# A change to a kernel

A Trainium2 kernel in raw Bass. Each change is traced through the code before it is run; then its result is given, and at the end why.

## The inputs

From the reference program:

~~~python
kernel_name = 'mk_prb_d1_jaxref_r4_74f626'
~~~

The reference program's inputs, by name, type and shape:

~~~text
L0_attn_x: float32 [2, 2048, 256]
L0_attn_W_in: float32 [768, 256]
L0_attn_W_out: float32 [256, 256]
L0_ffn_ln_w: float32 [256]
L0_ffn_ln_b: float32 [256]
L0_ffn_router_w: float32 [256, 8]
L0_ffn_gate_w: float32 [8, 256, 512]
L0_ffn_up_w: float32 [8, 256, 512]
L0_ffn_down_w: float32 [8, 512, 256]
L0_ffn_sh_gate: float32 [256, 512]
L0_ffn_sh_up: float32 [256, 512]
L0_ffn_sh_down: float32 [512, 256]
~~~

## The kernel

This version passes the check below. Parts that the changes do not touch are left out, as marked.

~~~python
from contextlib import ExitStack
import numpy as np
import concourse.bass as bass
from concourse import mybir
ALU = mybir.AluOpType
ACT = mybir.ActivationFunctionType
AX = mybir.AxisListType.X
F32 = mybir.dt.float32
F32R = mybir.dt.float32r
I32 = mybir.dt.int32
P = 128
B, S, D = 2, 2048, 256
N = B * S
NT = N // P
BLK = 512
TPB = BLK // P
NB = N // BLK
UNIT = BLK // 2
TPU = UNIT // P
NC = D // P
HEADS = 16
DH = D // HEADS
I = 512
NI = I // P
E = 8
# ... lines 26 to 46 left out
def layout(*parts):
    at, where = 0, {}
    for name, width in parts:
        where[name] = (at, at + width)
# ... lines 51 to 53 left out
    ("ident", P), ("before", P), ("upto", P), ("ksum", M * R), ("qsum", M * R), ("tileno", E * ST))
# ... lines 55 to 84 left out
def token_layer_kernel(nc, consts, x, W_in, W_out, ln_w, ln_b, router_w, gate_w, up_w, down_w,
                       sh_gate, sh_up, sh_down, out):
    with ExitStack() as ctx:
# ... lines 88 to 91 left out
        def sem(name):
            return ctx.enter_context(nc.semaphore(name))
# ... lines 94 to 101 left out
        def const(name, part=P):
            a, b = CONST[name]
            return cst[0:part, a:b]
        ident = const("ident")
# ... lines 106 to 113 left out
        win_hi, win_lo = [view(3 * NC * D).rearrange("p (k s d) -> p k s d", k=NC, s=3) for _ in range(2)]
        xnT_hi, xnT_lo, xfT_hi, xfT_lo = [view(NC * BLK).rearrange("p (c n) -> p c n", c=NC) for _ in range(4)]
        gu_hi, gu_lo = [view(2 * NC * I) for _ in range(2)]
# ... lines 117 to 119 left out
        down_s = sb("down_s", [P, NI, D])
        wout = sb("wout", [P, NC, D])
# ... lines 122 to 127 left out
        x_now, x_next, xn, z, base, rest = [sb(n, [P, TPB, D]) for n in ("x_now", "x_next", "xn", "z", "base", "rest")]
# ... lines 129 to 135 left out
        NS = 5
        stats = sb("stats", [P, (NB + 1) * TPB * NS])
        stats_now = sb("stats_now", [P, 2 * TPB * NS])
        logit = sb("logit", [P, E, NT])
        expert_ends = sb("expert_ends", [P, E])
        place = sb("place", [P, NT], I32)
        place_now = sb("place_now", [P, TPB], I32)
        entry = sb("entry", [P, NT * 2], I32)
# ... lines 144 to 150 left out
        def pair(ap):
            return ap.rearrange("p (c n) -> p c n", c=NC)
# ... lines 153 to 156 left out
        x_all = flat(work[:, :, :]).rearrange("p (t d) -> p t d", d=D)
# ... lines 158 to 161 left out
        raw_gate = experts[:, 0:NC * I]
        raw_up = experts[:, NC * I:2 * NC * I]
        raw_in = experts[:, 2048:2048 + 6 * D].rearrange("p (s c d) -> p s c d", s=3, c=NC)
        raw_out = experts[:, 3584:3584 + 2 * D].rearrange("p (r d) -> p r d", r=2)
        raw_out_c = experts[:, 4096:4096 + 2 * D].rearrange("p (r d) -> p r d", r=2)
        grids = experts[:, 4608:4608 + 6 * E * NT].rearrange("p (k n) -> p k n", k=6)
# ... lines 168 to 172 left out
        stat = stats[:, :].rearrange("p (t s) -> p t s", s=NS)
        best = hid[:, 1, 0:NT]
        e_rows = [xn[:, k, :] for k in range(2)]
        e_xT = z[:, 0, :]
        e_rest = [work[:, 2 + k, 0:D] for k in range(2)]
        e_silu = work[:, 6, :]
        e_hid = [work[:, 7 + k, :] for k in range(2)]
        e_y = [work[:, 10 + k, 0:D] for k in range(2)]
        PIECES = 3
        PIECE = WCOLS // PIECES
        pK, pV, pQ, pG, pU, pS, pR, pT = [bank(n) for n in ("pK", "pV", "pQ", "pG", "pU", "pS", "pR", "pT")]
        ksum_at, qsum_at = pS[:, 0:TPU * R], pS[:, TPU * R:2 * TPU * R]
# ... lines 185 to 192 stand in the diff
            sem(n) for n in ("normed_ready", "turned", "zT_ready", "logT_ps", "logT_ready", "logit_ps", "logit_ready")]
        normed_stored = [sem(f"normed_stored{r}") for r in range(4)]
        gu_hi_ready, gu_lo_ready, out_sorted = sem("gu_hi_ready"), sem("gu_lo_ready"), sem("out_sorted")
        turned_w, whi_ready, wlo_ready, wout_ready = [sem(n) for n in ("turned_w", "whi_ready", "wlo_ready", "wout_ready")]
        route_step, onehot_ready, before_ps, best_ready, score_ready, place_ready, map_ready = [
            sem(n) for n in ("route_step", "onehot_ready", "before_ps", "best_ready", "score_ready", "place_ready", "map_ready")]
        x_now_in, x_next_in, now_copied, xn_ready, z_ready, base_ready = [
            sem(n) for n in ("x_now_in", "x_next_in", "now_copied", "xn_ready", "z_ready", "base_ready")]
        entry_copied, entries_stored = sem("entry_copied"), sem("entries_stored")
        pT_ps, pT_used, xnT_lo_ready, xfT_lo_ready = [sem(n) for n in ("pT_ps", "pT_used", "xnT_lo_ready", "xfT_lo_ready")]
        k_ps, v_ps, q_ps, v_used, kraw_ready, qraw_ready = [
            sem(n) for n in ("k_ps", "v_ps", "q_ps", "v_used", "kraw_ready", "qraw_ready")]
        uk_ready, yk_ready, sk_ready, rk_ready = [sem(n) for n in ("uk_ready", "yk_ready", "sk_ready", "rk_ready")]
        uq_ready, yq3_ready, yq2_ready, sq_ready, rq_ready = [
            sem(n) for n in ("uq_ready", "yq3_ready", "yq2_ready", "sq_ready", "rq_ready")]
        pool_step, kfeat_ready, qfeat_ready, ksum_ps, qsum_ps = [
            sem(n) for n in ("pool_step", "kfeat_ready", "qfeat_ready", "ksum_ps", "qsum_ps")]
        den_step, ksb_ready, qsb_ready, acc_kept, prefix_ps, recip_ready, wide_ready, spread_ps, quot_ready = [
            sem(n) for n in ("den_step", "ksb_ready", "qsb_ready", "acc_kept", "prefix_ps", "recip_ready", "wide_ready",
                             "spread_ps", "quot_ready")]
        g_ps, u_ps, silu_ready, hid_ready = [sem(n) for n in ("g_ps", "u_ps", "silu_ready", "hid_ready")]
        out_ps, rest_done, rest_stored, dve_step = sem("out_ps"), sem("rest_done"), sem("rest_stored"), sem("dve_step")
        w_landed = [sem(f"w_landed{e}") for e in range(E)]
        w_loaded, entries_back, seat_x_set, seat_r_set, seat_o_set = [
            sem(n) for n in ("w_loaded", "entries_back", "seat_x_set", "seat_r_set", "seat_o_set")]
        w_high, w_low = sem("w_high"), sem("w_low")
        row_in = [sem(f"row_in{h}") for h in range(2)]
        rest_in = [sem(f"rest_in{h}") for h in range(2)]
        out_stored = [sem(f"out_stored{h}") for h in range(2)]
        eg_ps = sem("eg_ps")
        eu_ps = [sem(f"eu_ps{h}") for h in range(2)]
        xT_ps, xT_kept, xT_hi_ready, xT_lo_ready, esilu_ready, ehid_ready, hT_ps, hT_hi_ready, hT_lo_ready, y_ps, y_ready = [
            sem(n) for n in ("xT_ps", "xT_kept", "xT_hi_ready", "xT_lo_ready", "esilu_ready", "ehid_ready", "hT_ps",
                             "hT_hi_ready", "hT_lo_ready", "y_ps", "y_ready")]
# ... lines 227 to 233 stand in the diff
        def piece(slot, n, part=None):
            if part is None:
                return experts[:, bass.ds(slot * WCOLS + n * PIECE, PIECE)]
            return rounded[:, bass.ds(slot * (2 * WCOLS) + (part * WCOLS + n * PIECE), PIECE)]
        def split_hi(act, slot, n):
            act.activation(piece(slot, n, 0), piece(slot, n), ACT.Copy).then_inc(w_high, 1)
        def split_lo(eng, slot, n):
            eng.tensor_tensor(piece(slot, n, 1), piece(slot, n), piece(slot, n, 0).bitcast(F32), ALU.subtract).then_inc(w_low, 1)
        block = ctx.enter_context(nc.Block())
        @block.sync
        def _(sp):
            for b in range(NB):
                sp.dma_start(x_all[:, TPB * b:TPB * (b + 1), :],
                             tiles_of(x_rows)[:, TPB * b:TPB * (b + 1), :]).then_inc(x_loaded[b], 16)
                if b == 0:
                    sp.dma_start(ident, consts[:, 0:P]).then_inc(first_loaded, 16)
                    sp.dma_start(router[:, :, :], router_w.rearrange("(c p) e -> p c e", p=P)).then_inc(first_loaded, 16)
                    for c in range(NC):
                        sp.dma_start(ln_scale[:, c:c + 1], ln_w[c * P:(c + 1) * P].unsqueeze(1)).then_inc(first_loaded, 16)
                        sp.dma_start(ln_shift[:, c:c + 1], ln_b[c * P:(c + 1) * P].unsqueeze(1)).then_inc(first_loaded, 16)
            w_rows = W_in.rearrange("(s h c g) d -> s c h g d", s=3, c=NC, g=HG)
            for s in range(3):
                for c in range(NC):
                    sp.dma_start(raw_in[:, s, c, :], w_rows[s, c]).then_inc(in_loaded, 16)
# ... lines 258 to 278 stand in the diff
                sp.dma_start(gate.rearrange("p (c n) -> p c n", c=NC), gate_w[e].rearrange("(c p) n -> p c n", p=P)).then_inc(w_landed[e], 16)
                sp.dma_start(up.rearrange("p (c n) -> p c n", c=NC), up_w[e].rearrange("(c p) n -> p c n", p=P)).then_inc(w_landed[e], 16)
                sp.dma_start(down.rearrange("p (i n) -> p i n", i=NI), down_w[e].rearrange("(i p) n -> p i n", p=P)).then_inc(w_landed[e], 16)
            def tell_loaded(e):
                sp.wait_ge(w_landed[e], 48)
                sp.sem_inc(w_loaded, 1)
            sp.wait_ge(map_ready, 1)
            sp.wait_ge(turned_w, 4)
            sp.wait_ge(gu_lo_ready, 2)
# ... lines 288 to 291 left out
            def body(b, first, last):
                if not first:
                    sp.wait_ge(rest_done, 2 * b)
                    sp.dma_start(tiles_of(rest_rows)[:, bass.ds((b - 1) * TPB, TPB), :], rest[:, :, :]).then_inc(rest_stored, 16)
                if not last:
                    sp.wait_ge(base_ready, b + 1)
                    load_block(x_now, b + 1, x_now_in)
                    if not isinstance(b, int) or b < NB - 2:
                        sp.wait_ge(z_ready, b + 2)
# ... lines 301 to 306 left out
            sp.wait_ge(rest_done, 2 * NB)
            sp.dma_start(tiles_of(rest_rows)[:, N // P - TPB:N // P, :], rest[:, :, :]).then_inc(rest_stored, 16)
            for e in range(SLOTS, E):
                sp.wait_ge(w_low, PIECES * (e - SLOTS + 1))
                load_expert(e)
                tell_loaded(e)
            sp.wait_ge(rest_stored, 16 * NB)
        @block.gpsimd
        def _(pool):
# ... lines 316 to 345 left out
            for rows in (expert_rows, rest_rows):
                for c in range(NC):
                    pool.dma_start(rows[N:N + 1, c * P:(c + 1) * P], zero_row[:, 0:P]).then_inc(pads_stored, 16)
            POOL_STEPS = 4
            def features(u, n0, names, ready, last_ps, done, waits):
# ... lines 351 to 359 left out
                pool.tensor_tensor(W["ur"], W[uname], W[rname], ALU.mult).then_inc(pool_step, 1)
# ... lines 361 to 365 left out
                pool.tensor_tensor(outs[4], W["ur"][:, 0:UNIT], W["ur"][:, UNIT:BLK], ALU.add).then_inc(done, 1)
                pool.wait_ge(done, u + 1)
# ... lines 368 to 372 left out
            def low(b, k, fill, lo, hi, done):
                pool.wait_ge(pT_used, 4 * b + fill + 1)
                steady(pool)
                pool.tensor_tensor(lo[:, k, :], xT_raw[:, k, :], hi[:, k, :].bitcast(F32), ALU.subtract).then_inc(done, 1)
# ... lines 377 to 379 left out
            def low_xf(b):
                for k in range(NC):
                    low(b, k, NC + k, xfT_lo, xfT_hi, xfT_lo_ready)
            def copy_stats(b, first=False):
                if not first:
# ... lines 385 to 390 stand in the diff
                pool.tensor_copy(entry_now[:, :], entry[:, bass.ds(b * TPB * 2, TPB * 2)]).then_inc(entry_copied, 1)
                pool.wait_ge(entry_copied, b + 1)
                steady(pool)
                for j in range(TPB):
# ... lines 395 to 397 left out
            def body(b, first, last):
                if not first:
# ... lines 400 to 405 left out
                    q_features(2 * b + 1)
                    store_entries(b)
                    low_xf(b + 1)
            def expert_0_lo(n):
# ... lines 410 to 416 stand in the diff
                pool.wait_ge(gu_hi_ready, n + 1)
# ... lines 418 to 428 stand in the diff
            body(NB - 1, False, True)
            store_entries(NB - 1)
            expert_0_lo(0)
            k_features(2 * NB - 1)
            q_features(2 * NB - 1)
            pool.wait_ge(entries_stored, 16 * NT)
# ... lines 435 to 438 left out
            for r in range(GB):
                pool.wait_ge(normed_stored[r], 16 * GROUPS)
# ... lines 441 to 492 left out
        def _(act):
            def roots(g):
                at = slice(g * GB * TPB, (g + 1) * GB * TPB)
                act.wait_ge(var_ready, g + 1)
                act.activation(small[:, 2:4, at], small[:, 0:2, at], ACT.Sqrt).then_inc(root_ready, 1)
            def affine(out_, ps, c):
                return act.activation(out_, ps, ACT.Identity, scale=ln_scale[:, c:c + 1], bias=ln_shift[:, c:c + 1])
            def keep_zT(b):
                act.wait_ge(turned, b + 1)
                if b >= 2:
                    act.wait_ge(logT_ps, b - 1)
                for c, ps in enumerate(((pK, pV), (pQ, pG))[b % 2]):
                    ins = affine(flat(ring_T[b % 2][:, :, :])[:, c * BLK:(c + 1) * BLK], ps[:, :], c)
                ins.then_inc(zT_ready, 1)
            def keep_logT(b):
                act.wait_ge(logT_ps, b + 1)
                act.wait_ge(logit_ps, b)
                act.activation(logT, pS[0:E, :], ACT.Copy).then_inc(logT_ready, 1)
            def keep_logits(b):
# ... lines 512 to 536 stand in the diff
                    ins = act.activation(out_[:, j, :], x_next[:, j, :], ACT.Identity,
# ... lines 538 to 544 stand in the diff
                normed(b, xn, 0, xn_ready)
                normed(b, z, 2, z_ready)
            def set_base(b, first):
                act.wait_ge(x_now_in, 16 * b + 16)
                act.wait_ge(now_copied, b + 1)
                if not first:
                    act.wait_ge(rest_done, 2 * b)
                    steady(act)
                for j in range(TPB):
                    at = j * NS
                    ins = act.activation(base[:, j, :], x_now[:, j, :], ACT.Identity,
                                         scale=stats_now[:, at + 4:at + 5], bias=stats_now[:, at + 1:at + 2])
                ins.then_inc(base_ready, 1)
            def keep_xn(b, k):
                act.wait_ge(pT_ps, 4 * b + k + 1)
                if not isinstance(b, int) or b:
                    act.wait_ge(xfT_lo_ready, 2 * b + (k - 1))
                    act.wait_ge(v_ps, 2 * b)
                    steady(act)
                act.activation(xT_raw[:, k, :], pT[:, :], ACT.Copy)
                act.activation(xnT_hi[:, k, :], pT[:, :], ACT.Copy).then_inc(pT_used, 1)
            def keep_xf(b, k):
                act.wait_ge(pT_ps, 4 * b + NC + k + 1)
                act.wait_ge(xnT_lo_ready, 2 * b + k + 1)
                act.wait_ge(u_ps, NI * b)
                steady(act)
                affine(xT_raw[:, k, :], pT[:, :], k)
                affine(xfT_hi[:, k, :], pT[:, :], k).then_inc(pT_used, 1)
            def keep_kq(u):
                for ps, have, used, name, done in ((pK, k_ps, uk_ready, "kraw", kraw_ready), (pQ, q_ps, uq_ready, "qraw", qraw_ready)):
# ... lines 575 to 577 left out
                    act.activation(W[name], ps[:, :], ACT.Copy).then_inc(done, 1)
            def k_squares(u):
                act.wait_ge(uk_ready, u + 1)
                steady(act)
                act.activation(W["yk"], W["uk"], ACT.Square, scale=0.25).then_inc(yk_ready, 1)
                act.wait_ge(yk_ready, u + 1)
                steady(act)
                act.activation(W["sk"], W["yk"], ACT.Square, bias=const("mhalf")).then_inc(sk_ready, 1)
                act.activation(W["rk"], W["yk"], ACT.Square, bias=const("mfive8")).then_inc(rk_ready, 1)
            def q_squares(u):
                act.wait_ge(uq_ready, u + 1)
                steady(act)
                act.activation(W["yq3"], W["uq"], ACT.Square, scale=0.25 * A3 ** 0.5).then_inc(yq3_ready, 1)
                act.activation(W["yq2"], W["uq"], ACT.Square, scale=0.25 * A2 ** 0.5).then_inc(yq2_ready, 1)
# ... lines 592 to 594 left out
                act.activation(W["sq"], W["yq3"], ACT.Square, bias=const("s4bias"), scale=A4 ** 0.5 / A3).then_inc(rq_ready, 1)
            def widen(u):
# ... lines 597 to 599 left out
                act.activation(recip_wide[:, :, :], recip[:, :].unsqueeze(2).to_broadcast([P, TPU * HEADS, HG]),
                               ACT.Copy).then_inc(wide_ready, 1)
# ... lines 602 to 606 left out
            def body(b, first, last):
                k_squares(2 * b)
                if not first:
                    widen(2 * b - 1)
                q_squares(2 * b)
                if not last:
                    norm_next(b + 1)
                keep_kq(2 * b + 1)
# ... lines 615 to 620 stand in the diff
                    act.wait_ge(w_loaded, 1)
                    for n in range(PIECES):
                        split_hi(act, 0, n)
                if not last:
                    keep_xn(b + 1, 1)
# ... lines 626 to 628 left out
                widen(2 * b)
                if not last:
                    keep_kq(2 * b + 2)
                gate(b, 2)
                gate(b, 3)
# ... lines 634 to 661 stand in the diff
            body(NB - 1, False, True)
            widen(2 * NB - 1)
            act.wait_ge(u_ps, NI * NB)
            act.wait_ge(w_loaded, 2)
            for n in range(PIECES):
# ... lines 667 to 669 left out
            def keep_xT(t, i, h):
# ... lines 671 to 679 left out
                act.activation(e_xT_hi[h], e_xT, ACT.Copy).then_inc(xT_hi_ready, 1)
            def expert_gate(t, h):
                act.wait_ge(eg_ps, t + 1)
                act.wait_ge(ehid_ready, t)
                act.activation(e_silu, e_gate[h][:, :], ACT.Silu, scale=score[:, bass.ds(2 * t + 1, 1)]).then_inc(esilu_ready, 1)
            def keep_hT(t):
# ... lines 686 to 688 left out
                act.activation(e_hT_hi, pQ[:, :], ACT.Copy).then_inc(hT_hi_ready, 1)
# ... lines 690 to 717 left out
        def _(dve):
# ... lines 719 to 723 left out
            for g in range(GROUPS):
# ... lines 725 to 738 left out
                dve.scalar_tensor_tensor(v[:, 1, :], v[:, 0, :], LN_EPS, v[:, 0, :], ALU.mult, ALU.add).then_inc(var_ready, 1)
# ... lines 740 to 746 left out
                for b in range(g * GB, (g + 1) * GB):
                    r = b % GB
                    if g:
                        dve.wait_ge(normed_stored[r], 16 * g)
                        dve.wait_ge(turned, b - GB + 1)
                    for j in range(TPB):
                        t = TPB * b + j
                        ins = dve.tensor_scalar(ring[r][:, j, :], x_all[:, t, :], moments[:, t, 0:1], stat[:, t, 2:3],
                                                ALU.subtract, ALU.mult)
                    ins.then_inc(normed_ready, 1)
                for k, s in ((1, 0), (3, 2)):
                    dve.scalar_tensor_tensor(stat[:, at, k], mean, -1.0, stat[:, at, s], ALU.mult, ALU.mult)
                dve.tensor_scalar(stat[:, at, 4], stat[:, at, 0], 1.0, None, ALU.add).then_inc(stats_ready, 1)
            dve.wait_ge(in_loaded, INS)
            for r in range(2):
# ... lines 762 to 767 stand in the diff
                ins.then_inc(route_step, 1)
                dve.wait_ge(route_step, rsteps[0])
            def by_tile(ap):
                return ap.rearrange("p e t -> p t e")
            equal, ranked, onehot, upto, where, sums = (grids[:, k, :].rearrange("p (e t) -> p e t", e=E) for k in range(6))
            first = hid[:, 1, 64:64 + NT]
            seats_f = hid[:, 1, 96:96 + NT]
            tiles_i = hid[:, 1, 128:128 + E].bitcast(I32)
            tiles_f, starts = (hid[:, 1, 136 + 8 * k:144 + 8 * k] for k in range(2))
            ends = expert_ends[:, :]
            past = grids[0:1, 0:2, :].rearrange("p a b -> p (a b)")[:, 0:E * ST].rearrange("p (e t) -> p e t", e=E)
            expert, begins, follower = (grids[0:1, 3, 64 * k:64 * k + ST] for k in range(3))
            around = grids[0:1, 4, 0:ST]
            dve.wait_ge(logit_ready, NB)
            dve.wait_ge(const_loaded, CONSTS)
            dve.wait_ge(const_set, 4)
            dve.tensor_reduce(best, by_tile(logit[:, :, :]), AX, ALU.max).then_inc(best_ready, 1)
            dve.wait_ge(best_ready, 1)
            route_op(dve.tensor_tensor(equal, logit[:, :, :], best[:, None, :].to_broadcast([P, E, NT]), ALU.is_equal))
# ... lines 787 to 811 stand in the diff
                dve.wait_ge(prefix_ps, u)
                dve.tensor_tensor(ksb[:, :], ksum_at, const("kbias"), ALU.add).then_inc(den_step, 1)
                dve.wait_ge(den_step, DEN_STEPS * u + 1)
                if not first:
                    dve.wait_ge(acc_kept, b)
                dve.tensor_tensor(acc[:, R:2 * R], acc[:, 0:R], ksb[:, 0:R], ALU.add).then_inc(ksb_ready, 1)
            def denominator(u, b, keep):
                dve.wait_ge(qsum_ps, u + 1)
                dve.tensor_tensor(qsb[:, :], qsum_at, const("qbias"), ALU.add).then_inc(qsb_ready, 1)
                dve.wait_ge(prefix_ps, u + 1)
                dve.tensor_tensor(acc[:, 0:R], acc[:, R:2 * R], ksb[:, R:2 * R], ALU.add).then_inc(den_step, 1)
                dve.wait_ge(qsb_ready, u + 1)
                dve.tensor_tensor(prod[:, :], qsb[:, :], prefix_at, ALU.mult).then_inc(den_step, 1)
                dve.wait_ge(den_step, DEN_STEPS * u + 3)
                if keep:
                    dve.tensor_scalar(acc[:, 0:R], acc[:, 0:R], KEEP(b), None, ALU.mult).then_inc(acc_kept, 1)
                dve.wait_ge(recip_ready, u)
                dve.tensor_reduce(den[:, :], prod[:, :].rearrange("p (j m h) -> p j h m", j=TPU, m=M), AX,
                                  ALU.add).then_inc(den_step, 1)
                dve.wait_ge(den_step, DEN_STEPS * u + 4)
                dve.tensor_scalar(den[:, :], den[:, :], DEN_EPS, None, ALU.add).then_inc(den_step, 1)
# ... lines 833 to 835 left out
            def quotient(u, a):
                dve.wait_ge(spread_ps, u + 1)
                dve.tensor_tensor(num[:, a], num[:, a], spread_at.unsqueeze(1).to_broadcast([P, NC, UNIT]),
                                  ALU.mult).then_inc(quot_ready, 1)
# ... lines 840 to 842 left out
            def hidden(b, n):
# ... lines 844 to 846 left out
                dve.tensor_tensor(hid[:, n, :], silu[:, :], pU[:, :], ALU.mult).then_inc(hid_ready, 1)
# ... lines 848 to 856 left out
            def unit(b, a, first):
# ... lines 858 to 937 left out
                else:
                    step(dve.tensor_scalar(terms[:, :, :, 0:1], run[:, :, :, UNIT:UNIT + 1], KEEP(b), None, ALU.mult))
# ... lines 940 to 942 left out
                    sums_of_k(u, b, True)
                assert count[0] == UNIT_STEPS, count[0]
            dve.wait_ge(zero_set, 3)
            dve.wait_ge(pads_stored, 80)
# ... lines 947 to 952 stand in the diff
            route_op(dve.tensor_scalar(expert, expert, float(E - 1), None, ALU.min))
            route_op(dve.scalar_tensor_tensor(around[:, 1:ST], expert[:, 1:ST], float(E), expert[:, 0:ST - 1], ALU.mult, ALU.add))
            route_op(dve.tensor_scalar(around[:, 0:1], expert[:, 0:1], float(E), None, ALU.mult))
            route_op(dve.scalar_tensor_tensor(tile_expert[:, 0:ST - 1], expert[:, 1:ST], float(E * E), around[:, 0:ST - 1], ALU.mult, ALU.add))
            dve.tensor_copy(tile_expert[:, ST - 1:ST], around[:, ST - 1:ST])
            route_op(dve.memset(begins[:, 0:1], 0.0))
            route_op(dve.tensor_tensor(begins[:, 1:ST], expert[:, 1:ST], expert[:, 0:ST - 1], ALU.subtract))
            route_op(dve.tensor_scalar(follower, expert, 1.0, None, ALU.add))
            route_op(dve.tensor_tensor(follower, follower, begins, ALU.mult))
            route_op(dve.tensor_scalar(begins, follower, float(E), None, ALU.is_lt))
            dve.tensor_tensor(tile_split[:, :], follower, begins, ALU.mult).then_inc(map_ready, 1)
# ... lines 964 to 976 left out
            def expert_hidden(t, i, h):
# ... lines 978 to 981 left out
                dve.scalar_tensor_tensor(e_hid[h], e_up[h][:, :], score[:, bass.ds(2 * t + 1, 1)], e_silu,
                                         ALU.mult, ALU.mult).then_inc(ehid_ready, 1)
            def expert_out(t, i, h):
# ... lines 985 to 987 left out
                dve.tensor_tensor(e_y[h], e_rest[h], pS[:, 0:D], ALU.add).then_inc(y_ready, 1)
# ... lines 989 to 1020 left out
        def _(pe):
            pe.wait_ge(first_loaded, FIRSTS)
            def turn(b, g, r):
                pe.wait_ge(normed_ready, b + 1)
                if not (isinstance(b, int) and b < 2):
                    pe.wait_ge(zT_ready, b - 1)
                for c, ps in enumerate(((pK, pV), (pQ, pG))[r % 2]):
                    for j in range(TPB):
                        ins = pe.transpose(ps[:, j * P:(j + 1) * P], ring[r][:, j, c * P:(c + 1) * P], ident)
                ins.then_inc(turned, 1)
            def route(b, r):
                zT = flat(ring_T[r % 2][:, :, :])
                pe.wait_ge(zT_ready, b + 1)
                pe.wait_ge(logT_ready, b)
                for c in range(NC):
                    ins = pe.matmul(pS[0:E, :], router[:, c, :], zT[:, c * BLK:(c + 1) * BLK], start=(c == 0), stop=(c == NC - 1))
                ins.then_inc(logT_ps, 1)
            def turn_logits(b):
                pe.wait_ge(logT_ready, b + 1)
                pe.wait_ge(logit_ready, b)
                steady(pe)
# ... lines 1042 to 1082 stand in the diff
                for lh, ll, rh, rl in terms_:
                    for a, b_ in ((ll, rh), (lh, rl), (lh, rh)):
                        ins = pe.matmul(ps, a, b_, start=(k == 0), stop=(k == n - 1))
                        k += 1
                return ins
            def turn_block(b, k, src, ready, fill):
                pe.wait_ge(ready, b + 1)
                pe.wait_ge(pT_used, 4 * b + fill)
                for j in range(TPB):
                    ins = pe.transpose(pT[:, j * P:(j + 1) * P], src[:, j, k * P:(k + 1) * P], ident)
                ins.then_inc(pT_ps, 1)
            def turn_xn(b, k):
# ... lines 1095 to 1105 stand in the diff
                        ins = product(ps[:, c * UNIT:(c + 1) * UNIT],
                                      [(win_hi[:, k, part, cols], win_lo[:, k, part, cols], xnT_hi[:, k, tok], xnT_lo[:, k, tok])
                                       for k in range(NC)])
                    ins.then_inc(done, 1)
            def gate_up(b, n):
# ... lines 1111 to 1113 left out
                for ps, part, free, done in ((pG, 0, silu_ready, g_ps), (pU, 1, hid_ready, u_ps)):
                    pe.wait_ge(free, NI * b + n)
# ... lines 1116 to 1119 left out
                    product(ps[:, :], terms_).then_inc(done, 1)
            def head_sums(u, side):
                names = list(FS)[side * M:(side + 1) * M]
                out_, ready, mat, done = ((ksum_at, kfeat_ready, "ksum", ksum_ps), (qsum_at, qfeat_ready, "qsum", qsum_ps))[side]
# ... lines 1124 to 1130 left out
                ins.then_inc(done, 1)
            def prefix(u):
# ... lines 1133 to 1135 left out
                pe.matmul(prefix_at, const("ones"), acc[:, :], start=False, stop=True).then_inc(prefix_ps, 1)
# ... lines 1137 to 1156 left out
            def body(b, first, last):
# ... lines 1158 to 1172 left out
                if not last:
                    project(b + 1, 0)
# ... lines 1175 to 1177 left out
                if not last:
                    turn_z(b + 1, 0)
                head_sums(2 * b + 1, 0)
                if not last:
                    turn_z(b + 1, 1)
# ... lines 1183 to 1196 stand in the diff
            body(NB - 1, False, True)
            spread(2 * NB - 1)
            down_shared(NB - 1, 1)
            def turn_rows(t, i, h):
                pe.wait_ge(row_in[h], 16 * i + 16)
                pe.wait_ge(xT_kept, t)
                for c in range(NC):
                    ins = pe.transpose(pT[:, c * P:(c + 1) * P], e_rows[h][:, c * P:(c + 1) * P], ident)
                ins.then_inc(xT_ps, 1)
            def split_product(ps, lhs_hi, lhs_lo, at, width, parts):
                passes = [(lhs, part, k) for lhs, part in ((lhs_hi, 0), (lhs_hi, 1), (lhs_lo, 0)) for k in range(parts)]
# ... lines 1208 to 1211 left out
            def up_or_gate(t, h, part, at):
                ps, done = ((e_gate[h], eg_ps), (e_up[h], eu_ps[h]))[part]
                split_product(ps[:, :], e_xT_hi[h], e_xT_lo[h], at + part * PIECE, I, NC).then_inc(done, 1)
# ... lines 1215 to 1220 left out
            def down(t, at):
                pe.wait_ge(hT_lo_ready, t + 1)
                pe.wait_ge(y_ready, t)
                split_product(pS[:, 0:D], e_hT_hi, e_hT_lo, at + 2 * PIECE, D, NI).then_inc(y_ps, 1)
# ... lines 1225 to 1271 left out
~~~

## The check

Each version is built for the chip and then run in the instruction-level simulator with its race detector on. The run must end, and the outputs must be finite and agree with the reference within bounds. A version can fail by a data race, a semaphore race, a deadlock, NaN or inf, wrong values, a read of memory that it has not written, or a refusal by the build. The simulator fills memory that was never written with NaN and refuses most reads of bytes that still belong to an earlier tile.

## Change 1, to the kernel above

~~~diff
--- before.py
+++ after.py
@@ -185,8 +185,8 @@
         prefix_at, spread_at = pR[:, 0:TPU * R], pR[:, UNIT:2 * UNIT]
         e_gate, e_up = (pK, pG), (pV, pU)
         x_loaded = [sem(f"x_loaded{b}") for b in range(NB)]
-        first_loaded, const_loaded, in_loaded, raw_loaded, const_set, zero_set, pads_stored, passed = [
-            sem(n) for n in ("first_loaded", "const_loaded", "in_loaded", "raw_loaded", "const_set", "zero_set", "pads_stored",
+        first_loaded, const_loaded, in_loaded, raw_loaded, down_loaded, const_set, zero_set, pads_stored, passed = [
+            sem(n) for n in ("first_loaded", "const_loaded", "in_loaded", "raw_loaded", "down_loaded", "const_set", "zero_set", "pads_stored",
                              "passed")]
         stat_step, var_ready, root_ready, stats_ready = [sem(n) for n in ("stat_step", "var_ready", "root_ready", "stats_ready")]
         normed_ready, turned, zT_ready, logT_ps, logT_ready, logit_ps, logit_ready = [
@@ -227,7 +227,7 @@
         FIRSTS = 16 * (2 + 2 * NC)
         CONSTS = 16 * 2
         INS = 16 * (3 * NC + 1)
-        RAWS = 16 * 3
+        RAWS = 16 * 2
         GROUPS, GB = 2, 4
         def steady(eng):
             eng.sem_inc(passed, 1)
@@ -258,21 +258,19 @@
             sp.dma_start(raw_out, W_out.rearrange("(r p) d -> p r d", p=P)).then_inc(in_loaded, 16)
             def load_block(into, b, done):
                 sp.dma_start(into[:, :, :], tiles_of(x_rows)[:, bass.ds(b * TPB, TPB), :]).then_inc(done, 16)
-            load_block(x_next, 0, x_next_in)
+            sp.dma_start(raw_gate.rearrange("p (c n) -> p c n", c=NC), sh_gate.rearrange("(c p) n -> p c n", p=P)).then_inc(raw_loaded, 16)
+            sp.dma_start(raw_up.rearrange("p (c n) -> p c n", c=NC), sh_up.rearrange("(c p) n -> p c n", p=P)).then_inc(raw_loaded, 16)
             tileno_at = slice(*CONST["tileno"])
             sp.dma_start(cst[:, P:tileno_at.start], consts[:, P:tileno_at.start]).then_inc(const_loaded, 16)
             sp.dma_start(cst[0:1, tileno_at], consts[0:1, tileno_at]).then_inc(const_loaded, 16)
-            sp.dma_start(raw_gate.rearrange("p (c n) -> p c n", c=NC), sh_gate.rearrange("(c p) n -> p c n", p=P)).then_inc(raw_loaded, 16)
-            sp.dma_start(raw_up.rearrange("p (c n) -> p c n", c=NC), sh_up.rearrange("(c p) n -> p c n", p=P)).then_inc(raw_loaded, 16)
+            sp.dma_start(down_s[:, :, :], sh_down.rearrange("(i p) n -> p i n", p=P)).then_inc(down_loaded, 16)
             load_block(x_now, 0, x_now_in)
-            sp.dma_start(down_s[:, :, :], sh_down.rearrange("(i p) n -> p i n", p=P)).then_inc(raw_loaded, 16)
+            load_block(x_next, 1, x_next_in)
             with sp.Fori(0, GROUPS) as g:
                 for r in range(GB):
                     sp.wait_ge(normed_ready, g * GB + (r + 1))
                     sp.dma_start(tiles_of(expert_rows)[:, bass.ds(g * (GB * TPB) + r * TPB, TPB), :],
                                  ring[r]).then_inc(normed_stored[r], 16)
-            sp.wait_ge(z_ready, 1)
-            load_block(x_next, 1, x_next_in)
             def load_expert(e):
                 at = (e % SLOTS) * WCOLS
                 gate, up, down = (experts[:, at + k * NC * I:at + (k + 1) * NC * I] for k in range(3))
@@ -385,6 +383,8 @@
                     pool.wait_ge(base_ready, b)
                 pool.tensor_copy(stats_now[:, :], stats[:, bass.ds(b * (TPB * NS), 2 * TPB * NS)]).then_inc(now_copied, 1)
             def store_entries(b):
+                pool.wait_ge(score_ready, 1)
+                pool.wait_ge(place_ready, 1)
                 pool.wait_ge(entries_stored, 16 * TPB * b)
                 steady(pool)
                 pool.tensor_copy(place_now[:, :], place[:, bass.ds(b * TPB, TPB)])
@@ -410,7 +410,7 @@
                 pool.wait_ge(w_high, n + 1)
                 steady(pool)
                 split_lo(pool, 0, n)
-            pool.wait_ge(stats_ready, GROUPS)
+            pool.wait_ge(stats_ready, 1)
             copy_stats(0, True)
             low_xn(0)
             for n, raw in enumerate((raw_gate, raw_up)):
@@ -418,11 +418,10 @@
                 at = slice(n * NC * I, (n + 1) * NC * I)
                 pool.tensor_tensor(gu_lo[:, at], raw, gu_hi[:, at].bitcast(F32), ALU.subtract).then_inc(gu_lo_ready, 1)
             low_xf(0)
+            pool.wait_ge(stats_ready, GROUPS)
             for r in range(GB):
                 pool.wait_ge(normed_stored[r], 16 * GROUPS)
             pool.wait_ge(pads_stored, 80)
-            pool.wait_ge(score_ready, 1)
-            pool.wait_ge(place_ready, 1)
             body(0, True, False)
             with pool.Fori(1, NB - 1) as b:
                 body(b, False, False)
@@ -512,25 +511,6 @@
                 act.wait_ge(logit_ps, b + 1)
                 act.activation(logit[:, :, b * TPB:(b + 1) * TPB],
                                pR[:, 0:TPB * E].rearrange("p (j e) -> p e j", e=E), ACT.Copy).then_inc(logit_ready, 1)
-            roots(0)
-            act.wait_ge(first_loaded, FIRSTS)
-            for b in range(NB):
-                if b == 2:
-                    roots(1)
-                keep_zT(b)
-                if b:
-                    keep_logT(b - 1)
-                if b > 1:
-                    keep_logits(b - 2)
-            keep_logT(NB - 1)
-            keep_logits(NB - 2)
-            keep_logits(NB - 1)
-            for s in range(3):
-                act.wait_ge(turned_w, s + 1)
-                act.activation(win_hi[:, :, s, :], pair((pK, pV, pQ)[s][:, :]), ACT.Copy).then_inc(whi_ready, 1)
-            act.wait_ge(turned_w, 4)
-            act.activation(wout[:, :, :], pair(pU[:, :]), ACT.Copy).then_inc(wout_ready, 1)
-            act.wait_ge(const_set, 4)
             def normed(b, out_, k, done):
                 for j in range(TPB):
                     at = (TPB + j) * NS + k
@@ -538,7 +518,7 @@
                                          scale=stats_now[:, at:at + 1], bias=stats_now[:, at + 1:at + 2])
                 ins.then_inc(done, 1)
             def norm_next(b):
-                act.wait_ge(x_next_in, 16 * b + 16)
+                act.wait_ge(x_next_in, 16 * b)
                 act.wait_ge(now_copied, b)
                 act.wait_ge(pT_ps, 4 * b)
                 steady(act)
@@ -615,6 +595,11 @@
                 set_base(b, first)
                 if not last:
                     keep_xn(b + 1, 0)
+                if first:
+                    act.wait_ge(best_ready, 1)
+                    act.wait_ge(zero_set, 3)
+                    act.activation(entry[:, :].bitcast(F32).rearrange("p (t c) -> p t c", c=2)[:, :, 1:2], best.unsqueeze(2),
+                                   ACT.Sigmoid).then_inc(score_ready, 1)
                 gate(b, 0)
                 if last:
                     act.wait_ge(v_ps, 2 * NB)
@@ -634,28 +619,49 @@
                 if not last:
                     keep_xf(b + 1, 0)
                     keep_xf(b + 1, 1)
-            act.wait_ge(x_next_in, 16)
-            act.wait_ge(now_copied, 1)
             def first_block(out_, k, done):
                 for j in range(TPB):
                     at = j * NS + k
-                    ins = act.activation(out_[:, j, :], x_next[:, j, :], ACT.Identity,
-                                         scale=stats_now[:, at:at + 1], bias=stats_now[:, at + 1:at + 2])
+                    ins = act.activation(out_[:, j, :], x_all[:, j, :], ACT.Identity,
+                                         scale=stats[:, at:at + 1], bias=stats[:, at + 1:at + 2])
                 ins.then_inc(done, 1)
-            first_block(xn, 0, xn_ready)
-            keep_xn(0, 0)
-            keep_xn(0, 1)
+            def round_in(s):
+                act.wait_ge(turned_w, s + 1)
+                act.activation(win_hi[:, :, s, :], pair((pU, pU, pT)[s][:, :]), ACT.Copy).then_inc(whi_ready, 1)
+            def round_gu(n):
+                act.wait_ge(raw_loaded, RAWS)
+                act.activation(gu_hi[:, n * NC * I:(n + 1) * NC * I], (raw_gate, raw_up)[n], ACT.Copy).then_inc(gu_hi_ready, 1)
+            roots(0)
+            act.wait_ge(first_loaded, FIRSTS)
+            for b in range(NB):
+                if b == 2:
+                    act.wait_ge(stats_ready, 1)
+                    first_block(xn, 0, xn_ready)
+                    first_block(z, 2, z_ready)
+                    roots(1)
+                keep_zT(b)
+                if b:
+                    keep_logT(b - 1)
+                if b > 1:
+                    keep_logits(b - 2)
+                if b == 2:
+                    round_in(0)
+                elif b in (3, 4):
+                    keep_xn(0, b - 3)
+                elif b == 5:
+                    round_gu(0)
+                elif b in (6, 7):
+                    round_in(b - 5)
+            keep_logT(NB - 1)
+            keep_logits(NB - 2)
+            act.wait_ge(turned_w, 4)
+            act.activation(wout[:, :, :], pair(pU[:, :]), ACT.Copy).then_inc(wout_ready, 1)
+            keep_logits(NB - 1)
+            round_gu(1)
+            keep_xf(0, 0)
+            act.wait_ge(const_set, 4)
             keep_kq(0)
-            first_block(z, 2, z_ready)
-            act.wait_ge(raw_loaded, RAWS)
-            for n, raw in enumerate((raw_gate, raw_up)):
-                act.activation(gu_hi[:, n * NC * I:(n + 1) * NC * I], raw, ACT.Copy).then_inc(gu_hi_ready, 1)
-            keep_xf(0, 0)
             keep_xf(0, 1)
-            act.wait_ge(best_ready, 1)
-            act.wait_ge(zero_set, 3)
-            act.activation(entry[:, :].bitcast(F32).rearrange("p (t c) -> p t c", c=2)[:, :, 1:2], best.unsqueeze(2),
-                           ACT.Sigmoid).then_inc(score_ready, 1)
             body(0, True, False)
             with act.Fori(1, NB - 1) as b:
                 body(b, False, False)
@@ -762,6 +768,10 @@
                 ins = dve.tensor_copy(raw_out_c[:, r, :].rearrange("p (c h g) -> p c h g", c=NC, g=HG),
                                       raw_out[:, r, :].rearrange("p (h c g) -> p c h g", c=NC, g=HG))
             ins.then_inc(out_sorted, 1)
+            for s in range(3):
+                dve.wait_ge(whi_ready, s + 1)
+                dve.tensor_tensor(win_lo[:, :, s, :], pair((pU, pU, pT)[s][:, :]), win_hi[:, :, s, :].bitcast(F32),
+                                  ALU.subtract).then_inc(wlo_ready, 1)
             rsteps = [0]
             def route_op(ins):
                 rsteps[0] += 1
@@ -787,25 +797,11 @@
             route_op(dve.tensor_tensor(ranked, equal, rank, ALU.mult))
             route_op(dve.tensor_reduce(first, by_tile(ranked), AX, ALU.max))
             dve.tensor_tensor(onehot, ranked, first[:, None, :].to_broadcast([P, E, NT]), ALU.is_equal).then_inc(onehot_ready, 1)
-            for s in range(3):
-                dve.wait_ge(whi_ready, s + 1)
-                dve.tensor_tensor(win_lo[:, :, s, :], pair((pK, pV, pQ)[s][:, :]), win_hi[:, :, s, :].bitcast(F32),
-                                  ALU.subtract).then_inc(wlo_ready, 1)
             dve.wait_ge(before_ps, 1)
             flat_upto, flat_sums = upto.rearrange("p e t -> p (e t)"), sums.rearrange("p e t -> p (e t)")
             route_op(dve.tensor_tensor_scan(flat_upto, flat(tilemask), pR[:, 0:E * NT], 0.0, ALU.mult, ALU.add))
             route_op(dve.tensor_tensor(flat_sums, flat_upto, pR[:, 0:E * NT], ALU.subtract))
             route_op(dve.tensor_tensor(where.rearrange("p e t -> p (e t)"), flat_sums, pS[:, 0:E * NT], ALU.add))
-            route_op(dve.tensor_scalar(tiles_i, upto[:, :, NT - 1], float(P - 1), None, ALU.add))
-            route_op(dve.tensor_scalar(tiles_i, tiles_i, P.bit_length() - 1, None, ALU.arith_shift_right))
-            route_op(dve.tensor_scalar(tiles_f, tiles_i, 1.0, None, ALU.max))
-            route_op(dve.tensor_tensor_scan(ends, tiles_f, tiles_f, 0.0, ALU.add, ALU.bypass))
-            route_op(dve.tensor_tensor(starts, ends, tiles_f, ALU.subtract))
-            route_op(dve.tensor_scalar(starts, starts, float(P), None, ALU.mult))
-            route_op(dve.tensor_tensor(sums, where, starts.unsqueeze(2).to_broadcast([P, E, NT]), ALU.add))
-            route_op(dve.tensor_tensor(where, sums, onehot, ALU.mult))
-            route_op(dve.tensor_reduce(seats_f, by_tile(where), AX, ALU.add))
-            dve.tensor_copy(place[:, :], seats_f).then_inc(place_ready, 1)
             DEN_STEPS = 5
             def sums_of_k(u, b, first):
                 dve.wait_ge(ksum_ps, u + 1)
@@ -947,6 +943,16 @@
             for r in range(GB):
                 dve.wait_ge(normed_stored[r], 16 * GROUPS)
             unit(0, 0, True)
+            route_op(dve.tensor_scalar(tiles_i, upto[:, :, NT - 1], float(P - 1), None, ALU.add))
+            route_op(dve.tensor_scalar(tiles_i, tiles_i, P.bit_length() - 1, None, ALU.arith_shift_right))
+            route_op(dve.tensor_scalar(tiles_f, tiles_i, 1.0, None, ALU.max))
+            route_op(dve.tensor_tensor_scan(ends, tiles_f, tiles_f, 0.0, ALU.add, ALU.bypass))
+            route_op(dve.tensor_tensor(starts, ends, tiles_f, ALU.subtract))
+            route_op(dve.tensor_scalar(starts, starts, float(P), None, ALU.mult))
+            route_op(dve.tensor_tensor(sums, where, starts.unsqueeze(2).to_broadcast([P, E, NT]), ALU.add))
+            route_op(dve.tensor_tensor(where, sums, onehot, ALU.mult))
+            route_op(dve.tensor_reduce(seats_f, by_tile(where), AX, ALU.add))
+            dve.tensor_copy(place[:, :], seats_f).then_inc(place_ready, 1)
             route_op(dve.tensor_tensor(past, const("tileno", 1).rearrange("p (e t) -> p e t", e=E),
                                        ends[0:1, :].unsqueeze(2).to_broadcast([1, E, ST]), ALU.is_ge))
             route_op(dve.tensor_reduce(expert, by_tile(past), AX, ALU.add))
@@ -1042,41 +1048,6 @@
                 for j in range(TPB):
                     ins = pe.transpose(pR[:, j * E:(j + 1) * E], logT[:, j * P:(j + 1) * P], ident[0:E, 0:E])
                 ins.then_inc(logit_ps, 1)
-            turn(0, 0, 0)
-            turn(1, 0, 1)
-            route(0, 0)
-            turn(2, 0, 2)
-            turn_logits(0)
-            route(1, 1)
-            turn(3, 0, 3)
-            turn_logits(1)
-            route(2, 2)
-            with pe.Fori(1, GROUPS) as g:
-                for r in range(GB):
-                    b = g * GB + r
-                    turn(b, g, r)
-                    turn_logits(b - 2)
-                    route(b - 1, (r - 1) % GB)
-            turn_logits(NB - 2)
-            route(NB - 1, GB - 1)
-            turn_logits(NB - 1)
-            pe.wait_ge(in_loaded, INS)
-            pe.wait_ge(zT_ready, NB)
-            for s, ps in enumerate((pK, pV, pQ)):
-                for k in range(NC):
-                    for c in range(NC):
-                        ins = pe.transpose(ps[:, k * D + c * P:k * D + (c + 1) * P], raw_in[:, s, c, k * P:(k + 1) * P], ident)
-                ins.then_inc(turned_w, 1)
-            pe.wait_ge(out_sorted, 1)
-            for c in range(NC):
-                for r in range(2):
-                    ins = pe.transpose(pU[:, c * D + r * P:c * D + (r + 1) * P], raw_out_c[:, r, c * P:(c + 1) * P], ident)
-            ins.then_inc(turned_w, 1)
-            pe.wait_ge(onehot_ready, 1)
-            pe.wait_ge(const_loaded, CONSTS)
-            pe.wait_ge(const_set, 4)
-            pe.matmul(pS[:, 0:E * NT], const("before"), grids[:, 2, :], start=True, stop=True)
-            pe.matmul(pR[:, 0:E * NT], const("ones"), grids[:, 2, :], start=True, stop=True).then_inc(before_ps, 1)
             def product(ps, terms_):
                 n = 3 * len(terms_)
                 k = 0
@@ -1095,11 +1066,12 @@
                 turn_block(b, k, xn, xn_ready, k)
             def turn_z(b, k):
                 turn_block(b, k, z, z_ready, NC + k)
-            def project(b, a):
+            def project(b, a, some=(0, 1, 2)):
                 u = 2 * b + a
                 tok = slice(a * UNIT, (a + 1) * UNIT)
                 pe.wait_ge(xnT_lo_ready, 2 * b + 2)
-                for ps, part, free, done in ((pK, 1, kraw_ready, k_ps), (pQ, 0, qraw_ready, q_ps), (pV, 2, v_used, v_ps)):
+                kqv = ((pK, 1, kraw_ready, k_ps), (pQ, 0, qraw_ready, q_ps), (pV, 2, v_used, v_ps))
+                for ps, part, free, done in [kqv[n] for n in some]:
                     pe.wait_ge(free, u)
                     for c in range(NC):
                         cols = slice(c * P, (c + 1) * P)
@@ -1183,14 +1155,57 @@
                 prefix(2 * b + 1)
                 head_sums(2 * b + 1, 1)
                 down_shared(b, 0)
+            def turn_in(s):
+                for k in range(NC):
+                    for c in range(NC):
+                        ins = pe.transpose((pU, pU, pT)[s][:, k * D + c * P:k * D + (c + 1) * P], raw_in[:, s, c, k * P:(k + 1) * P], ident)
+                ins.then_inc(turned_w, 1)
+            turn(0, 0, 0)
+            turn(1, 0, 1)
+            route(0, 0)
+            turn(2, 0, 2)
+            turn_logits(0)
+            route(1, 1)
+            turn(3, 0, 3)
+            pe.wait_ge(in_loaded, INS)
+            turn_in(0)
+            turn_xn(0, 0)
+            turn_logits(1)
+            route(2, 2)
+            for b in range(GB, NB):
+                turn(b, b // GB, b % GB)
+                if b == GB:
+                    turn_xn(0, 1)
+                turn_logits(b - 2)
+                route(b - 1, (b - 1) % GB)
+                if b == NB - 2:
+                    pe.wait_ge(wlo_ready, 1)
+                    turn_in(1)
+            pe.wait_ge(pT_used, 2)
+            turn_in(2)
+            turn_logits(NB - 2)
+            route(NB - 1, GB - 1)
+            pe.wait_ge(out_sorted, 1)
+            pe.wait_ge(wlo_ready, 2)
+            for c in range(NC):
+                for r in range(2):
+                    ins = pe.transpose(pU[:, c * D + r * P:c * D + (r + 1) * P], raw_out_c[:, r, c * P:(c + 1) * P], ident)
+            ins.then_inc(turned_w, 1)
             pe.wait_ge(wlo_ready, 3)
-            turn_xn(0, 0)
-            turn_xn(0, 1)
-            project(0, 0)
             turn_z(0, 0)
+            turn_logits(NB - 1)
+            pe.wait_ge(zT_ready, NB)
+            project(0, 0, (0,))
+            pe.wait_ge(onehot_ready, 1)
+            pe.wait_ge(const_loaded, CONSTS)
+            pe.wait_ge(const_set, 4)
+            pe.matmul(pS[:, 0:E * NT], const("before"), grids[:, 2, :], start=True, stop=True)
+            pe.matmul(pR[:, 0:E * NT], const("ones"), grids[:, 2, :], start=True, stop=True).then_inc(before_ps, 1)
+            project(0, 0, (1, 2))
             turn_z(0, 1)
             pe.wait_ge(wout_ready, 1)
             pe.wait_ge(gu_lo_ready, 2)
+            pe.wait_ge(down_loaded, 16)
             body(0, True, False)
             with pe.Fori(1, NB - 1) as b:
                 body(b, False, False)
~~~

### Trace

1. The hunks, in order.
 - A new semaphore `down_loaded`; `RAWS` falls from 48 to 32.
 - SP: `raw_gate` and `raw_up` load earlier, `down_s` counts on `down_loaded`, and `x_next` is first loaded with block 1.
 - Pool: the `score_ready`/`place_ready` waits move into `store_entries`; `copy_stats(0)` waits for `stats_ready` 1, and the wait for 2 moves later.
 - ACT: the prologue is rebuilt. `first_block` reads `x_all` and `stats`, W_in parts go through pU, pU, pT, `norm_next` waits `16 * b`, and the sigmoid moves into `body(0)`.
 - DVE: the `win_lo` loop moves up; ten instructions from `tiles_i` to `place` move behind `unit(0, 0, True)`.
 - PE: the Fori is unrolled, with `turn_in`, `turn_xn` and a split `project` interleaved.

2. DMA counts. `raw_loaded` receives two DMAs, 32 = `RAWS`. `down_loaded` receives 16, and PE waits 16 before `body(0)`. `x_next_in` reaches 16 with block 1; `norm_next(1)` waits 16. SP at b=0 waits `z_ready` 2, which `norm_next(1)` gives, and then loads block 2; `norm_next(2)` waits 32. The counts agree.

3. Block 0 source. `first_block` reads `x_all[:, 0..3, :]` and `stats` columns of tiles 0 to 3 after `stats_ready` 1. DVE has by then normalised group 0 from the same `x_all`, so the data has landed, and `stat[:, at, k]` for group 0 is written. `copy_stats(0, True)` copies 2*TPB = 8 tiles, inside group 0's 16; group 1 writes other columns. No unwritten byte is read here.

4. Does bank pU get rewritten too soon? `turn_in(0)` fills it. ACT rounds it (`whi_ready` 1), and DVE subtracts after that (`wlo_ready` 1). `turn_in(1)` comes behind `pe.wait_ge(wlo_ready, 1)`, the W_out transposes behind `wlo_ready` 2, and `body(0)` behind `wout_ready` 1. DVE waits for `whi_ready` before its read, so the ACT read is covered as well.

5. Bank pT. `turn_xn(0, 0)` needs `pT_used` 0, `turn_xn(0, 1)` needs 1, and `turn_in(2)` waits for 2. Its readers finish by `wlo_ready` 3, awaited before `turn_z(0, 0)`. `keep_xn` makes two reads and increments on the second; the Trainium skill's PSUM page calls the ScalarE queue strict FIFO, and both reads are on it. Pool never reads pT: `low` takes `xT_raw`.

6. The prologue as a cycle hunt.
 - b=2: ACT needs `stats_ready` 1, then `keep_zT(2)`, `keep_logT(1)` (route(1)), `keep_logits(0)`, `round_in(0)`. PE reaches `turn_in(0)` after `turn(3)`, which needs `zT_ready` 2. Met.
 - b=3: `route(2)` needs `zT_ready` 3 and `logT_ready` 2; `turn_logits(1)` needs `logit_ready` 1. All come from ACT's b=2 trip. ACT then does `keep_xn(0, 0)`.
 - b=4: `turn_xn(0, 1)` needs `pT_used` 1, already given at b=3.
 - b=6: `turn_in(1)` follows `route(5)`; ACT does `round_in(1)` last in its trip. DVE's `wlo_ready` 1 needs both groups normalised, W_in landed and `whi_ready` 1; none waits on b=6.
 - b=7: `turn_in(2)`, then `turn_logits(6)`, which needs `logT_ready` 7, given before `round_in(2)`.
 - Tail: `turn_logits(7)` needs `logit_ready` 7; `keep_logits(6)` precedes the `turned_w` 4 wait.
 No printed wait closes a cycle.

7. Tail of the prologue. `project(0, 0, (0,))` writes pK after `zT_ready` 8, so the ring reads are over. The `before` and `ones` matmuls write pS and pR after `onehot_ready`, itself behind `logit_ready` 8. ACT passes `keep_xf(0, 0)` on `xnT_lo_ready` 1, then `keep_kq(0)`. Pool needs `gu_hi_ready` 2 before `low_xf(0)`; `round_gu(1)` stands before `keep_xf(0, 0)`. `turn_z(0, 1)` needs `pT_used` 3. Everything advances.

8. Pool formerly could not start `body(0)` before `place_ready`. Can PE's `head_sums(0, 0)` now overwrite pS while DVE reads it for `where`? PE waits for the key features, which need `rk_ready`, which ACT gives after `uk_ready`. If `uk` comes from DVE's `unit`, it follows the `where` step on the same engine. The line that increments `uk_ready` is left out, so this stays undecided.

9. `store_entries(0)` follows `q_features(1)` on Pool. `place_ready` comes right after `unit(0, 0)` on DVE, whose needs do not include `store_entries`. The entry read also waits for `score_ready`. Ordered.

10. `best` is `hid[:, 1, 0:NT]`, and `hidden(b, n)` writes `hid[:, n, :]`. The sigmoid that reads `best` now stands before `gate(b, 0)`, so the silu that `hidden(0, 1)` consumes is issued later on ACT. That overwrite comes after the read.

11. The moved DVE chain writes `tiles_i` (`hid[:, 1, 128:136]`), `tiles_f` and `starts` (136 to 152) and `seats_f` (96 to 128). All lie in `hid[:, 1, :]`. They were written before `unit(0, 0, True)`; now they are written after it. `upto`, `where` and `onehot` live in `grids`, inside `experts`, and slot loads wait for `map_ready`, so the inputs survive. Are the outputs harmless?

12. `hidden(0, 1)` puts silu(gate) times up of block 0, hidden part 1, into `hid[:, 1, 0:512]`, and the shared down product reads it in `down_shared`. On ACT, `gate(b, 0)`, `gate(b, 2)` and `gate(b, 3)` are printed, so `gate(b, 1)` must fall in the three lines left out before `widen(2 * b)`. The quotient of unit 2b waits for `spread_ps`, which follows that `widen`. The silu of part 1 is thus produced during the first unit, two parts per unit. The body of `unit` is left out, so the trip holding `hidden(0, 1)` is not proved.

13. A second printed hint: `tiles_f` and `starts` occupy `hid` scratch, but `ends`, the one value of that chain that DVE reads after `unit(0, 0, True)` in the passing code, has its own buffer `expert_ends`. That fits a unit that overwrites `hid[:, 1, :]`.

14. Under that placement, columns 96 to 151 of hidden part 1 are replaced by seat numbers (up to thousands), integer bit patterns and tile counts before PE multiplies by `down_s`. PE waits for later `hid_ready` counts from the DVE queue, and if a DVE wait in the left-out body of `unit` also covers `hidden(0, 1)` before these writes, the loss looks like finite wrong rows for tokens 96 to 151 rather than an unordered access. If `hidden(0, 1)` instead sits in `unit(0, 1)`, it rewrites all 512 columns and the chain is harmless.

15. Weighing. The semaphores, pU/pT reuse and DMA counts close. The most probable fault is the moved seat chain reusing `hid[:, 1, 96:152]` after the first unit has stored live hidden values there, giving finite errors in block 0's shared output. The pS ordering of step 8 is a weaker possibility. The forecast is wrong values, with real doubt because `unit` is left out.

Verdict before the run: it gives wrong values (chance of passing: 42 in 100).

### Result

The version passed the check.

## Why change 1 passed

A near version deadlocked:

~~~text
DeadlockException: Deadlock detected!
simulate(): machine quiescent with 5 timeline(s) still parked — deadlock:
  Core 0: PL waits for ACT, ACT waits for PE, PE waits for PL.
  The program has branches, so an instruction said to be still to come may never run.
  Core 0: PL is stuck at I-305 (EventSemaphore, just before kernel.py:357): score_ready (Sem143) is 0 and must be >= 1. ACT I-997 (Activation, kernel.py:601) would add 1, but comes 6 instructions after I-991, where ACT is stuck.
[cut]
~~~

From that version to this one:

~~~diff
--- before.py
+++ after.py
@@ -384,4 +384,6 @@
                 pool.tensor_copy(stats_now[:, :], stats[:, bass.ds(b * (TPB * NS), 2 * TPB * NS)]).then_inc(now_copied, 1)
             def store_entries(b):
+                pool.wait_ge(score_ready, 1)
+                pool.wait_ge(place_ready, 1)
                 pool.wait_ge(entries_stored, 16 * TPB * b)
                 steady(pool)
@@ -421,6 +423,4 @@
                 pool.wait_ge(normed_stored[r], 16 * GROUPS)
             pool.wait_ge(pads_stored, 80)
-            pool.wait_ge(score_ready, 1)
-            pool.wait_ge(place_ready, 1)
             body(0, True, False)
             with pool.Fori(1, NB - 1) as b:
~~~

The riskiest place is the new home of the sigmoid. `score_ready` is now raised inside ACT's `body(0)`, behind `keep_xn(b + 1, 0)`, and `place_ready` is raised on DVE behind `unit(0, 0, True)`. If Pool still asked for both before `body(0, True, False)`, it would hold back its own part of that first trip.

The near version has those two waits there. Its message gives the cycle: Pool waits for ACT on `score_ready` (0, needs 1), ACT waits for PE, and PE waits for Pool. ACT stands at I-991, and the increment at I-997 is 6 instructions later. The message as printed does not name the waits of ACT and PE. Likely PE lacked something Pool produces in `body(0)`, such as `kfeat_ready`.

In the passing version `store_entries` opens with `pool.wait_ge(score_ready, 1)` and `pool.wait_ge(place_ready, 1)`. In Pool's body it follows `q_features(2 * b + 1)`, so this trip's feature work is issued first. The waits still precede the copies of `place` and `entry`, so no entry is read early.

The deciding rule, from the code and the message: a wait must not precede, on its engine, work its increment depends on. Before the change, ACT raised `score_ready` ahead of `body(0)` and DVE raised `place_ready` ahead of `unit(0, 0, True)`.

On a chip. No chip run of this version is shown, and a pass in the simulator leaves that open.

The trace in hindsight. Steps 12, 13 and 15 went wrong. Step 12 assumed two hidden parts per unit and said itself that the trip of `hidden(0, 1)` was not proved. Step 14 rightly left a harmless branch open, yet step 15 and the verdict took the harmful one. Step 13 treated `expert_ends` as support, but a separate buffer does not show when `hid[:, 1, :]` is written. The passing run shows no value outside the bounds from the seat chain; which placement holds is not settled by the printed lines.

The real risk was met only in part. Step 6 hunted cycles in the prologue alone, step 8 noticed that Pool now starts `body(0)` earlier without saying why it must, and step 9 checked the order of `place_ready` but not the path from Pool through PE and ACT to the sigmoid. The near version's deadlock shows that the moved waits are needed; the printed order, `keep_xn(b + 1, 0)` before the sigmoid and `q_features(2 * b + 1)` before `store_entries(b)`, fits it but does not prove it alone.

To carry over. When an increment moves into a loop body or behind its first unit, follow every wait on it and check that the waiting engine has already issued the work that the increment depends on. A scratch overlap whose harmful order is not shown should not decide the forecast.
